# A change to a kernel

A Trainium2 kernel in raw Bass. Each change is traced through the code before it is run; then its result is given, and at the end why.

## The inputs

From the reference program:

~~~python
kernel_name = 'mk_adaln_attn_ffn_d2_seqx_r4_9a46e1'
~~~

The reference program's inputs, by name, type and shape:

~~~text
x: float32 [8, 512, 256]
cond_512: float32 [8, 128]
itok_BxS_0_999: int32 [8, 512]
itok_BxS_0_4: int32 [8, 512]
cond_64: float32 [8, 64]
fside_Bx32_0: float32 [8, 32]
mask_BxS_ik0: int32 [8, 512]
L0_cond_k_aff_w: float32 [256, 128]
L0_cond_k_aff_b: float32 [256]
L0_cond_k_w: float32 [256, 256]
L0_cond_k_b: float32 [256]
L0_cond_o_aff_w: float32 [256, 128]
L0_cond_o_aff_b: float32 [256]
L0_cond_o_w: float32 [256, 256]
L0_cond_o_b: float32 [256]
L0_attn_w_qkv: float32 [768, 256]
L0_attn_b_qkv: float32 [768]
L0_attn_w1_write: float32 [64, 256]
L0_attn_w2_write: float32 [64, 256]
L0_attn_w1_read: float32 [64, 256]
L0_attn_w2_read: float32 [64, 256]
L0_attn_w_out: float32 [256, 256]
L0_attn_b_out: float32 [256]
L0_attn_decay_logits: float32 [16]
L0_attn_bias_scale: float32 [16]
L0_cond2_pw_g: float32 [250, 256]
L0_cond2_pw_b: float32 [250, 256]
L0_cond2_cp_g: float32 [5, 256]
L0_cond2_cp_b: float32 [5, 256]
L0_cond2_tm_g: float32 [5, 256]
L0_cond2_tm_b: float32 [5, 256]
L0_cond2_ms_g: float32 [3, 256]
L0_cond2_ms_b: float32 [3, 256]
L0_cond2_mem_W1: float32 [128, 256]
L0_cond2_mem_b1: float32 [256]
L0_cond2_mem_W2: float32 [256, 256]
L0_cond2_mem_b2: float32 [256]
L0_cond2_mem_g: float32 [256]
L0_cond2_mem_be: float32 [256]
L0_cond2_noi_W1: float32 [64, 256]
L0_cond2_noi_b1: float32 [256]
L0_cond2_noi_W2: float32 [256, 256]
L0_cond2_noi_b2: float32 [256]
L0_cond2_noi_g: float32 [256]
L0_cond2_noi_be: float32 [256]
L0_cond2_res_W1: float32 [32, 256]
L0_cond2_res_b1: float32 [256]
L0_cond2_res_W2: float32 [256, 256]
L0_cond2_res_b2: float32 [256]
L0_cond2_res_g: float32 [256]
L0_cond2_res_be: float32 [256]
L0_cond2_int_W1: float32 [1536, 256]
L0_cond2_int_b1: float32 [256]
L0_cond2_int_W2: float32 [256, 256]
L0_cond2_int_b2: float32 [256]
L0_cond2_int_g: float32 [256]
L0_cond2_int_be: float32 [256]
L0_cond2_aw: float32 [6]
L0_ffn_Wr: float32 [256, 8]
L0_ffn_br: float32 [8]
L0_ffn_W1: float32 [8, 256, 1024]
L0_ffn_b1: float32 [8, 1024]
L0_ffn_W2: float32 [8, 1024, 256]
L0_ffn_b2: float32 [8, 256]
L1_cond_down_project: float32 [256, 64]
L1_cond_down_gamma: float32 [128, 64]
L1_cond_down_beta: float32 [128, 64]
L1_cond_up_project: float32 [64, 256]
L1_cond_up_gamma: float32 [128, 256]
L1_cond_up_beta: float32 [128, 256]
L1_attn_Wq: float32 [256, 256]
L1_attn_bq: float32 [256]
L1_attn_Wk: float32 [256, 256]
L1_attn_bk: float32 [256]
L1_attn_Wv: float32 [256, 256]
L1_attn_bv: float32 [256]
L1_attn_Wo: float32 [256, 256]
L1_attn_bo: float32 [256]
L1_attn_orf: float32 [64, 16]
L1_cond2_W_dec: float32 [128, 7710]
L1_cond2_b_dec: float32 [7710]
L1_cond2_V: float32 [30, 256]
L1_ffn_weight_q: int8 [256, 256]
L1_ffn_weight_scale: float32 [256]
L1_ffn_bias: float32 [256]
~~~

## The kernel

This version passes the check below. Parts that the changes do not touch are left out, as marked.

~~~python
from contextlib import ExitStack
import numpy as np
import concourse.bass as bass
from concourse import mybir
F32 = mybir.dt.float32
BF16 = mybir.dt.bfloat16
I32 = mybir.dt.int32
I8 = mybir.dt.int8
U32 = mybir.dt.uint32
ALU = mybir.AluOpType
ACT = mybir.ActivationFunctionType
X = mybir.AxisListType.X
P = 128
B, S, D = 8, 512, 256
T = S // P
K2 = D // P
H, DH = 16, 16
HG = 4
E, CAP, HID = 8, 80, 1024
SLOTS = E * CAP
ROWS = B * CAP
ST = ROWS // P
KH = HID // P
M = 64
LN_EPS = 1e-5
MASKED = 1.0e30
LARGE = 3.0e38
ROUND = 12582912.0
NOFF = 6
KR = 30
# ... lines 31 to 33 left out
AT = {"var1": -5, "z": -4, "h1": -3, "h1b": 0, "var2": 1, "kx": 0, "h2": 3,
      "x": -5, "kxmm": -4, "t": 1, "h": 8, "s": 12, "u": 15, "y": 21, "f": 27, "pos": 36,
      "pair": 3, "full": 18, "turn1": 55}
def offsets(fields):
    out, at = {}, 0
    for name, n in fields:
        out[name] = (at, at + n)
        at += n
    return out, at
def spread(ap, at, n, step=0):
    dims = [list(d) for d in ap.ap]
    dims.insert(at, [step, n])
    return bass.AP(ap.tensor, ap.offset, dims)
def program(nc, a, out, scratch_kind="Internal", parts="ABC"):
    R0, n0 = offsets(ROWS0)
    R1, n1 = offsets(ROWS1)
    x1_d = nc.dram_tensor("x1_d", [B, P, T, D], F32, kind=scratch_kind).ap()
    gate_d = nc.dram_tensor("gate_d", [B, P, 4 * T], F32, kind=scratch_kind).ap()
    buf_d = nc.dram_tensor("buf_d", [E * ROWS + 2 * S, D], F32, kind=scratch_kind).ap()
    y_d = nc.dram_tensor("y_d", [E * ROWS, D], F32, kind=scratch_kind).ap()
    prow_d = nc.dram_tensor("prow_d", [B, 2 * D + 2 * M + 2 * D], F32, kind=scratch_kind).ap()
    wdec_d = nc.dram_tensor("wdec_d", [B, P, K2, D], F32, kind=scratch_kind).ap()
    PR = {"demk": (0, D), "dg": (D, D + M), "db": (D + M, D + 2 * M), "ug": (D + 2 * M, 2 * D + 2 * M),
          "ub": (2 * D + 2 * M, 3 * D + 2 * M), "bias": (3 * D + 2 * M, 4 * D + 2 * M)}
    top = ExitStack()
    with top:
        def sb_in(ctx, name, shape, dt=F32):
            return ctx.enter_context(nc.sbuf_tensor(name, shape, dt))
        bank = [top.enter_context(nc.psum_tensor(f"bank{i}", [P, 512], F32)) for i in range(8)]
        ident = sb_in(top, "ident", [P, P])
        pcol = sb_in(top, "pcol", [P, B, 8])
        eps_ln = sb_in(top, "eps_ln", [P, 2])
        class Sems:
            def __init__(self, ctx, prefix):
                self.ctx, self.prefix, self.by = ctx, prefix, {}
            def __call__(self, name):
                if name not in self.by:
                    self.by[name] = self.ctx.enter_context(nc.semaphore(f"{self.prefix}_{name}"))
                return self.by[name]
            def clear(self):
                nums = [s.num for s in self.by.values()]
                nc.all_engine_barrier(sems_to_clear=range(min(nums), max(nums) + 1))
        def chain_of(eng, sem):
            n = [0]
            def done(ins):
                n[0] += 1
                ins.then_inc(sem, 1)
                return n[0]
            def settle():
                eng.wait_ge(sem, n[0])
            return done, settle
        if True:
            l0 = ExitStack()
            with l0:
# ... lines 88 to 99 left out
                negb = sb("negb", [P, P], BF16)
                identb = sb("identb", [P, P], BF16)
# ... lines 102 to 111 left out
                with st:
# ... lines 113 to 148 left out
                    NG = 4
# ... lines 150 to 154 left out
                    UT_BANK = (0, 1, 2, 7)
                    sctx = ExitStack()
                    with sctx:
                        s = Sems(sctx, "s0")
                        with nc.Block() as block:
# ... lines 160 to 199 left out
                            def _(pool):
                                pool.memset(zero[:], 0.0).then_inc(s("zero_ok"), 1)
                                pool.memset(ones[:], 1.0).then_inc(s("ones_ok"), 1)
                                pool.memset(eps_ln[:, 0:1], LN_EPS).then_inc(s("ones_ok"), 1)
                                pool.memset(eps_ln[:, 1:2], 1e-8).then_inc(s("ones_ok"), 1)
                            @block.tensor
                            def _(pe):
# ... lines 207 to 251 left out
                                pe.wait_ge(s("ut_ok"), NG)
                                pe.matmul(bank[7][0:B, 0:D], ul[:, :], vv[:, :], start=True, stop=True).then_inc(s("brow_mm"), 1)
                                for n in range(B * K2):
                                    if n >= 3:
# ... lines 256 to 279 left out
                            def _(act):
# ... lines 281 to 305 left out
                                for g in range(NG):
                                    act.wait_ge(s("ut_mm"), g + 1)
                                    act.copy(ut[:, g, :], bank[UT_BANK[g]][0:KR, :]).then_inc(s("ut_ok"), 1)
                                act.wait_ge(s("mvar"), 1)
                                act.activation(mmv[:, :, 2:3], mmv[:, :, 1:2], ACT.Sqrt, bias=eps_ln[0:B, 0:1]).then_inc(s("msd"), 1)
# ... lines 311 to 435 left out
                NPR = 4
# ... lines 437 to 439 left out
                qT = sb("qT", [P, HG, S])
                NKB = 4 * (T - 1) + T + 1
                kk = sb("kk", [P, HG, NKB * P])
                def blocks(g, at, n):
                    ap = kk[:, g, at * P:(at + 1) * P]
                    return ap if n == 1 else bass.AP(ap.tensor, ap.offset, [list(ap.ap[0]), [(T + 1) * P, n], list(ap.ap[-1])])
                tiles_of = lambda src, n: src[:, 0:P] if n == 1 else src[:, 0:n * P].rearrange("p (n k) -> p n k", k=P)
                KEYS = ((0, 4, 4), (1, 4, 3), (4, 3, 0), (8, 2, 1), (12, 1, 2))
# ... lines 448 to 470 left out
                pe8 = sb("pe8", [P, 8, T, E])
                picks = sb("picks", [P, T, E], BF16)
                sm = sb("sm", [P, 16, T])
                gi = sb("gi", [P, 4, T])
                sx = sb("sx", [P, 3, 2, T])
                sidx = sb("sidx", [P, 2, T], I32)
                units = [(2 * (2 * d + x) + c, i) for d in range(H // 4) for i in (3, 0, 2, 1) for c in range(2) for x in range(2)]
                N = len(units)
                long_before = [sum(i == T - 1 for _, i in units[0:u]) for u in range(N)]
                QK_BANK = (4, 5, 0, 1)
                PARTS = ((0, 5), (5, 9))
                SIDE = (6, 7)
                def iteration(b1, b2, b3):
                    lctx = ExitStack()
                    with lctx:
                        s = Sems(lctx, "a")
                        def started(*streams):
                            return [[g, next(g)] for g in streams]
                        def advance(streams, slot):
                            for pair in streams:
                                while pair[1] is not None and pair[1] <= slot:
                                    pair[1] = next(pair[0], None)
                        def interleave(unit, streams):
                            for u in range(0, N, 2):
                                if b2 is not None:
                                    unit(u)
                                advance(streams, u)
                                advance(streams, u + 1)
                            assert all(due is None for _, due in streams)
                        with nc.Block() as block:
                            @block.sync
                            def _(sp):
                                if b1 is not None:
                                    sp.dma_start(xT, a["xT"][b1].rearrange("p m s -> p m s")).then_inc(s("x_in"), 16)
                                    sp.dma_start(demk, spread(prow_d[b1, 0:D], 0, P)).then_inc(s("x_in"), 16)
# ... lines 506 to 511 left out
                                if b2 is not None:
                                    sp.dma_start(xN[:], a["xN"][b2]).then_inc(s("xn_in"), 16)
                                if b3 is not None:
                                    sp.wait_ge(s("sidx_ok"), 1)
# ... lines 516 to 523 left out
                                def gather(src, dst, k):
                                    for t in range(T):
                                        if k:
                                            pool.wait_ge(s(f"gath{t}"), 16 * k)
                                        pool.indirect_dma_start(
                                            out=dst[:, t, :], out_offset=None, in_=src,
                                            in_offset=bass.IndirectOffsetOnAxis(ap=ids[:, k * T + t:k * T + t + 1].bitcast(U32), axis=0))\
                                            .then_inc(s(f"gath{t}"), 16)
# ... lines 532 to 547 left out
                                def products(t):
                                    for n, (lo, hi) in enumerate(PARTS):
                                        if t:
                                            pool.wait_ge(s("sc_low"), 2 * (t - 1) + n + 1)
                                        pool.tensor_tensor(prod[:, lo:hi], spread(kx[:, t, 0:D], 1, hi - lo),
                                                           spread(kx[:, t, DH * lo:DH * lo + D], 1, hi - lo, DH), ALU.mult)\
                                            .then_inc(s("prod_ok"), 1)
# ... lines 555 to 610 left out
                            def _(pe):
# ... lines 612 to 692 left out
                                def project_lines():
                                    pe.wait_ge(s("c0_ok"), 1)
                                    for t in range(T):
                                        for lo, hi, at in ((0, 448, now), (448, 512, before)):
                                            for m in range(K2):
                                                mm = pe.matmul(bank[t][:, lo:hi], at(m, t), wvl[:, m, lo:hi],
                                                               start=(m == 0), stop=(m == K2 - 1))
                                        mm.then_inc(s("vl_mm"), 1)
                                def project():
                                    for t in range(T):
                                        if t >= 2:
                                            pe.wait_ge(s("vl_ok"), t - 1)
                                        for m in range(K2):
                                            mm = pe.matmul(bank[QK_BANK[t]][:], now(m, t), wqk[:, m, :], start=(m == 0), stop=(m == K2 - 1))
                                        mm.then_inc(s("qk_mm"), 1)
                                def turn_features():
                                    pe.wait_ge(s("vl_ok"), T)
                                    pe.wait_ge(s("qk_ok"), 1)
                                    pe.wait_ge(s("pad_ok"), 1)
                                    for g in range(HG):
                                        for side in range(2):
                                            n = 2 * g + side
                                            if g >= 2:
                                                pe.wait_ge(s(f"qkT_ok{g % 2}"), side + 1)
                                            for t in range(T):
                                                src = qk[:, t, side, HG * g:HG * g + HG, :].rearrange("p h r -> p (h r)")
                                                mm = pe.transpose(bank[n % 4][:, t * P:(t + 1) * P], src, ident[:])
                                            mm.then_inc(s("qkT_mm"), 1)
                                    pe.wait_ge(s("qkT_ok0"), 4)
                                    pe.wait_ge(s("qkT_ok1"), 4)
                                    pe.wait_ge(s("v_ok"), 1)
                                    pe.wait_ge(s("gap_ok"), 1)
                                def row_of(u):
                                    return units[u][0] // HG, 32 * (units[u][0] % HG)
                                def incidence(u):
                                    i = units[u][1]
                                    g, r = row_of(u)
                                    k = long_before[u]
                                    if k >= 2:
                                        pe.wait_ge(s("inc_used"), k - 1)
                                    if k % 2:
                                        pe.wait_ge(s("inc_mm"), k)
                                    if u == N // 2 + 4 * T:
                                        pe.wait_ge(s("att_ok"), 1)
                                    pe.matmul(bank[2][:, (k % 2) * P:(k % 2 + 1) * P], qT[r:r + 32, g, i * P:(i + 1) * P],
                                              kk[r:r + 32, g, (NKB - 1) * P:NKB * P], start=True, stop=True)\
                                        .then_inc(s("inc_mm"), 1)
                                def logits(u):
                                    i = units[u][1]
                                    g, r = row_of(u)
                                    n = min(i + 2, T) * P
                                    pe.matmul(bank[u % 2][:, 0:n], qT[r:r + 32, g, i * P:(i + 1) * P],
                                              kk[r:r + 32, g, T * i * P:T * i * P + n], start=True, stop=False)
                                def mask(u):
                                    i = units[u][1]
                                    pe.matmul(bank[u % 2][:, i * P:(i + 1) * P], identb[:], negb[:], start=False, stop=True)\
                                        .then_inc(s("score_mm"), 1)
                                def scores(u):
                                    if u >= 2:
                                        pe.wait_ge(s("max_ok"), u)
                                    if units[u][1] == T - 1:
                                        incidence(u)
                                    logits(u)
                                    logits(u + 1)
                                    if units[u][1] == T - 1:
                                        incidence(u + 1)
                                    mask(u)
                                    mask(u + 1)
                                def turn(u):
                                    h, i = units[u]
                                    pe.wait_ge(s("exp_ok"), u + 1)
                                    if u >= 2:
                                        pe.wait_ge(s("prT_ok"), u - 1)
                                    for j in range(i + 1):
                                        mm = pe.transpose(bank[3 + u % 2][:, j * P:(j + 1) * P], pr[:, u % NPR, j * P:(j + 1) * P], ident[:])
                                    mm.then_inc(s("turn_mm"), 1)
                                def values(u):
                                    i = units[u][1]
                                    pe.wait_ge(s("prT_ok"), u + 2)
                                    if u == N // 2:
                                        pe.wait_ge(s("raw_ok"), 1)
                                    for j in range(i + 1):
                                        for x in range(2):
                                            p, c = units[u + x][0] // 2, units[u + x][0] % 2
                                            r = 32 * (p % HG)
                                            mm = pe.matmul(bank[5][r:r + 32, i * P:(i + 1) * P], vp[:, j, p, DH * c:DH * c + 2 * DH],
                                                           prT[:, (u + x) % 3, j * P:(j + 1) * P], start=(c == 0 and j == 0), stop=(c == 1 and j == i))
                                    mm.then_inc(s("val_mm"), 1)
                                def turn_sums(c):
                                    pe.wait_ge(s("rinv_ok"), c + 1)
                                    pe.wait_ge(s("inc_used"), H // 2 + 4 if c == 0 else H)
                                    for t in range(T):
                                        mm = pe.transpose(bank[2][0:H // 2, t * P:(t + 1) * P], rinv[:, t, 8 * c:8 * c + 8], ident[:])
                                    mm.then_inc(s("rT_mm"), 1)
                                def broadcast_sums(c):
                                    pe.wait_ge(s("rT_ok"), c + 1)
                                    pe.matmul(bank[2][:], sel[:], rT, start=True, stop=True).then_inc(s("rb_mm"), 1)
                                def unit(u):
                                    if u + 2 < N:
                                        scores(u + 2)
                                    turn(u)
                                    turn(u + 1)
                                    if u:
                                        values(u - 2)
                                    if u == N // 2 + 4:
                                        turn_sums(0)
                                    if u == N // 2 + 6:
                                        broadcast_sums(0)
                                side = started(*[g() for g, on in ((router_stream, b3), (token_stream, b1)) if on is not None])
                                if b2 is not None:
                                    project_lines()
                                    project()
                                advance(side, AT["kxmm"])
                                if b2 is not None:
                                    turn_features()
                                    scores(0)
                                interleave(unit, side)
                                if b2 is not None:
                                    turn_sums(1)
                                    values(N - 2)
                                    broadcast_sums(1)
                                    pe.wait_ge(s("att_ok"), 2)
                                    for c in range(2):
                                        for t in (2 * c, 2 * c + 1):
                                            for m in range(K2):
                                                mm = pe.matmul(bank[c][:, (t % 2) * D:(t % 2 + 1) * D], aT2[:, m, t * P:(t + 1) * P],
# ... lines 819 to 821 left out
                            def _(act):
                                done, settle = chain_of(act, s("act_own"))
                                def token_stream():
                                    yield AT["kx"]
                                    act.wait_ge(s("kx_half"), 1)
                                    act.copy(kx[:, :, D:2 * D], kx[:, :, 0:D]).then_inc(s("kx_dup"), 1)
                                    yield AT["full"] + 2
                                    act.wait_ge(s("ex_in"), 1)
                                    act.activation(ex[:], ex[:], ACT.Exp, scale=0.25).then_inc(s("ex_ok"), 1)
                                    yield AT["turn1"] + 1
                                    for m in range(K2):
                                        act.wait_ge(s("aT_mm"), m + 1)
                                        act.copy(aT1[:, m, :], bank[SIDE[m]][:]).then_inc(s("aT_ok"), 1)
                                    yield AT["turn1"] + 3
                                    act.wait_ge(s("wk_ok"), 1)
# ... lines 837 to 842 left out
                                def router_stream():
                                    sd = lambda n: act.activation(mv[:, :, 2:3], mv[:, :, 1:2], ACT.Sqrt, bias=eps_ln[:, 0:1])\
                                        .then_inc(s(f"sd{n}"), 1)
                                    def out_of_bank(n):
                                        for m in range(K2):
                                            act.wait_ge(s("cat_mm"), 2 * n + m + 1)
                                            act.copy(cat[:, 2 * n + m, :], bank[SIDE[m]][:]).then_inc(s("cat_ok"), 1)
                                    yield AT["x"]
                                    act.wait_ge(s("var1"), 1)
# ... lines 852 to 871 left out
                                    for m in range(K2):
                                        act.wait_ge(s("fT_mm"), m + 1)
                                        act.copy(hT[:, m, :], bank[SIDE[m]][:]).then_inc(s("fT_ok"), 1)
                                    yield AT["f"] + 4
                                    act.wait_ge(s("re_in"), 1)
                                    act.activation(pe8[:, 0], pe8[:, 0], ACT.Exp).then_inc(s("re_ok"), 1)
                                def exps(u):
                                    h, i = units[u]
                                    n = (i + 1) * P
                                    act.wait_ge(s("max_ok"), u + 1)
                                    act.activation(pr[:, u % NPR, 0:n], pr[:, u % NPR, 0:n], ACT.Exp, scale=-1.0, bias=nmin[:, u % 4:u % 4 + 1],
                                                   accum_out=rsum[:, i, h:h + 1]).then_inc(s("exp_ok"), 1)
                                def turned(u):
                                    n = (units[u][1] + 1) * P
                                    act.wait_ge(s("turn_mm"), u + 1)
                                    if u >= 3:
                                        act.wait_ge(s("val_mm"), (u - 3) // 2 + 1)
                                    act.copy(prT[:, u % 3, 0:n], bank[3 + u % 2][:, 0:n]).then_inc(s("prT_ok"), 1)
                                def raw_out(c):
                                    act.wait_ge(s("val_mm"), (c + 1) * N // 4)
                                    act.copy(aT2[:, c, :], bank[5][:]).then_inc(s("raw_ok"), 1)
                                def sums_out(c):
                                    act.wait_ge(s("rT_mm"), c + 1)
                                    act.copy(rT, bank[2][0:H // 2, :]).then_inc(s("rT_ok"), 1)
                                def unit(u):
                                    for x in (u, u + 1):
                                        if x + 2 < N:
                                            exps(x + 2)
                                        turned(x)
                                    if u == N // 2:
                                        raw_out(0)
                                    if u == N // 2 + 4:
                                        sums_out(0)
                                side = started(*[g() for g, on in ((router_stream, b3), (token_stream, b1)) if on is not None])
                                advance(side, AT["x"])
                                if b2 is not None:
                                    for t in range(T):
                                        act.wait_ge(s("vl_mm"), t + 1)
                                        bl = bank[t]
                                        act.copy(bass.AP(vp, v_of(t, 0).offset, [list(v_of(t, 0).ap[0]), [3 * DH, H // 2], [2 * DH, 2], [1, DH]]),
                                                 bl[:, 0:D].rearrange("p (n c d) -> p n c d", c=2, d=DH))
                                        for dst, src in ((0, D), (64, D + 192), (128, D + 64)):
# ... lines 914 to 919 left out
                                    for g in (0, 2):
                                        act.wait_ge(s("qkT_mm"), 2 * g + 1)
                                        act.copy(qT[:, g, :], bank[(2 * g) % 4][:]).then_inc(s("qkT_ok0"), 1)
                                        act.wait_ge(s("qkT_mm"), 2 * g + 2)
                                        src = bank[(2 * g + 1) % 4]
                                        for at, n, v in KEYS:
                                            last = act.activation(blocks(g, at, n), tiles_of(src, n), ACT.Copy, scale=fack[:, g, v:v + 1])
                                        last.then_inc(s("qkT_ok0"), 1)
                                advance(side, -1)
                                if b2 is not None:
                                    exps(0)
                                    exps(1)
                                interleave(unit, side)
                                if b2 is not None:
                                    sums_out(1)
                                    raw_out(1)
                            @block.vector
                            def _(dve):
                                done, settle = chain_of(dve, s("dve_own"))
                                def token_weights():
                                    done(dve.tensor_copy(pc1[:], pcol[:, b1, :]))
                                    settle()
                                    for m in range(K2):
                                        done(dve.tensor_scalar(wk[:, m, :], kow[:, 0, m, :], pc1[:, m:m + 1], None, ALU.mult))
                                        dve.tensor_scalar(wo[:, m, :], kow[:, 1, m, :], pc1[:, 2 + m:3 + m], None, ALU.mult)
                                    settle()
                                    dve.wait_ge(s("x_in"), 32)
                                    dve.tensor_tensor(wk, wk, spread(demk, 1, K2), ALU.mult).then_inc(s("wk_ok"), 1)
# ... lines 948 to 988 left out
                                def moments(src, var):
                                    for t in range(T):
                                        done(dve.bn_stats(stat[:, t, :], src[:, t, :]))
                                    settle()
                                    for t in range(T):
                                        last = dve.bn_aggr(mv[:, t, 0:2], stat[:, t, :])
                                    last.then_inc(s(var), 1)
                                def normed(dst, src, sd, ready=None):
                                    dve.wait_ge(s(sd), 1)
                                    done(dve.reciprocal(mv[:, :, 3:4], mv[:, :, 2:3]))
                                    settle()
                                    for t in range(T):
                                        ins = dve.tensor_scalar(dst[:, t, :], src[:, t, :], mv[:, t, 0:1], mv[:, t, 3:4],
                                                                ALU.subtract, ALU.mult)
                                        ins.then_inc(s(ready), 1) if ready else done(ins)
                                    if ready:
                                        dve.wait_ge(s(ready), T)
                                    else:
                                        settle()
                                def affine(dst, src, gain, off, second, ready):
                                    done(dve.tensor_tensor(dst[:], src, gain, ALU.mult))
                                    yield second
                                    settle()
                                    dve.tensor_tensor(dst[:], dst[:], off, ALU.add).then_inc(s(ready), 1)
                                    dve.wait_ge(s(ready), 1)
# ... lines 1014 to 1093 left out
                                def features():
# ... lines 1095 to 1131 left out
                                    for g in (1, 3):
                                        dve.wait_ge(s("qkT_mm"), 2 * g + 1)
                                        dve.tensor_copy(qT[:, g, :], bank[(2 * g) % 4][:]).then_inc(s("qkT_ok1"), 1)
                                        dve.wait_ge(s("qkT_mm"), 2 * g + 2)
                                        src = bank[(2 * g + 1) % 4]
# ... lines 1137 to 1139 left out
                                def invert(c):
                                    dve.wait_ge(s("exp_ok"), (c + 1) * N // 2)
                                    dve.reciprocal(rinv[:, :, 8 * c:8 * c + 8], rsum[:, :, 8 * c:8 * c + 8]).then_inc(s("rinv_ok"), 1)
                                def divide(c):
                                    dve.wait_ge(s("raw_ok"), c + 1)
                                    dve.wait_ge(s("rb_mm"), c + 1)
                                    dve.tensor_tensor(aT2[:, c, :], aT2[:, c, :], bank[2][:], ALU.mult).then_inc(s("att_ok"), 1)
                                def biases(u):
                                    i = units[u][1]
                                    n = (i + 1) * P
                                    dve.wait_ge(s("score_mm"), u + 2)
                                    for x in range(2):
                                        h, lg = units[u + x][0], bank[(u + x) % 2]
                                        db = dpad[:, x * T * P:x * T * P + P]
                                        if i == T - 1:
                                            k = long_before[u + x] % 2
                                            dve.tensor_tensor(db, bank[2][:, k * P:(k + 1) * P], wdiag[:, h, :], ALU.mult).then_inc(s("inc_used"), 1)
                                        else:
                                            dve.tensor_tensor(db, lg[:, n:n + P], wdiag[:, h, :], ALU.mult).then_inc(s("db_ok"), 1)
                                    tiled = lambda ap: ap.rearrange("p (j k) -> p j k", k=P)
                                    for x in range(2):
                                        lg, dst = bank[(u + x) % 2], pr[:, (u + x) % NPR, 0:n]
                                        if i == T - 1:
                                            dve.wait_ge(s("inc_used"), long_before[u + x] + 1)
                                        else:
                                            dve.wait_ge(s("db_ok"), u + x - long_before[u + x] + 1)
                                        if u + x >= NPR:
                                            dve.wait_ge(s("turn_mm"), u + x - NPR + 1)
                                        add = dpad[:, (T - i) * P:(T + 1) * P] if x else tiled(dpad[:, 0:n])[:, ::-1]
                                        dve.tensor_tensor_reduce(dst if x else tiled(dst), lg[:, 0:n] if x else tiled(lg[:, 0:n]), add, 1.0, LARGE,
                                                                 ALU.add, ALU.min, nmin[:, (u + x) % 4:(u + x) % 4 + 1]).then_inc(s("max_ok"), 1)
                                def unit(u):
                                    if u + 2 < N:
                                        biases(u + 2)
                                    if u == N // 2:
                                        invert(0)
                                    if u == N // 2 + 6:
                                        divide(0)
# ... lines 1178 to 1207 left out
        def expert_loop():
            ctx = ExitStack()
            with ctx:
# ... lines 1211 to 1219 left out
                W = ROWS // 2
                if True:
                    sctx = ExitStack()
                    with sctx:
                        s = Sems(sctx, "e")
                        with nc.Block() as block:
                            @block.sync
                            def _(sp):
                                def store(k):
                                    sp.dma_start(y_d.rearrange("(e t p) d -> e p t d", p=P, t=ST)[k], yy[:, k % 2])\
                                        .then_inc(s(f"y_out{k % 2}"), 16)
# ... lines 1231 to 1247 left out
                            def _(pe):
                                def turned(k):
                                    pe.wait_ge(s(f"w1_in{k % 2}"), 48 * (k // 2 + 1))
                                    for t in range(ST):
                                        for m in range(K2):
                                            dst = bank[m][:, t * P:(t + 1) * P] if t < 4 else bank[2][:, m * P:(m + 1) * P]
                                            mm = pe.transpose(dst, er[:, k % 2, t, m * P:(m + 1) * P], ident[:])
                                    mm.then_inc(s("ebT_mm"), 1)
# ... lines 1256 to 1279 left out
                            def _(act):
                                for k in range(E):
                                    act.wait_ge(s(f"w1_in{k % 2}"), 48 * (k // 2 + 1))
                                    if k:
                                        act.wait_ge(s("y_mm"), ST * k)
                                    for n in range(2 * KH):
                                        act.wait_ge(s("h_mm"), k * 2 * KH + n + 1)
                                        act.activation(hid[:, n // 2, (n % 2) * W:(n % 2 + 1) * W], bank[n % 4][:, 0:W], ACT.Relu,
                                                       bias=eb1[:, k % 2, n // 2:n // 2 + 1]).then_inc(s("h_ok"), 1)
                            @block.vector
                            def _(dve):
                                def rows_out(k):
                                    dve.wait_ge(s("ebT_mm"), k + 1)
                                    for m in range(K2):
                                        dve.tensor_copy(eb[:, k % 2, m, 0:4 * P], bank[m][:]).then_inc(s("ebT_ok"), 1)
                                    dve.tensor_copy(eb[:, k % 2, :, 4 * P:5 * P], bank[2][:, 0:2 * P].rearrange("p (m r) -> p m r", m=K2))\
                                        .then_inc(s("ebT_ok"), 1)
# ... lines 1297 to 1313 left out
ST_IN, ST_DN, ST_UP, ST_QK = range(4)
ST_V, ST_KF = ST_QK + 2, ST_QK + 3
POOL_KF = (0, 2, 3, 5, 7)
QK_OUT = (2, 3, 0, 1, 2, 3)
ST_KV, ST_KVT, ST_O, ST_OT, ST_X3, ST_X3T, ST_Y, ST_Q, ST_ACC, STAGES = range(ST_KF + 4, ST_KF + 14)
def layer1(nc, a, out, bank, ident, sb_in, Sems, chain_of, x1_d, gate_d, y_d, prow_d, wdec_d, PR, R1, n1):
    NP = H // 2
    V1 = DH + 1
    l1 = ExitStack()
    with l1:
# ... lines 1324 to 1337 left out
        identb = sb("identb1", [P, P], BF16)
        row = lambda f: rows[:, R1[f][0]:R1[f][1]]
        LANES = 2
# ... lines 1341 to 1359 left out
        def in_stages(s, program):
            live = [program(n, lane_bufs[n], lambda name, n=n: s(f"{name}_{n}")) for n in range(LANES)]
            due = [next(g) for g in live]
            for stage in range(STAGES):
                for n, g in enumerate(live):
                    while due[n] is not None and due[n] <= stage:
                        due[n] = next(g, None)
            assert due == [None] * LANES
        def fetch_rows(sp, v, s, b):
            sp.dma_start(v["gi"][:].rearrange("p k t -> p (k t)"), gate_d[b]).then_inc(s("gi_in"), 16)
            sp.dma_start(v["x2"], x1_d[b]).then_inc(s("x_in"), 16)
        def row_numbers(dve, v, s):
            dve.wait_ge(s("gi_in"), 16)
            dve.tensor_copy(v["gidx"][:], v["gi"][:, 2:4, :]).then_inc(s("idx_ok"), 1)
        def gather_rows(pool, v, s):
            pool.wait_ge(s("idx_ok"), 1)
            for k in range(2):
                for t in range(T):
                    pool.indirect_dma_start(out=v["yg"][:, k, t, :], out_offset=None, in_=y_d,
                                            in_offset=bass.IndirectOffsetOnAxis(ap=v["gidx"][:, k, t:t + 1].bitcast(U32), axis=0))\
                        .then_inc(s(f"y_in{k}{t}"), 16)
        def gathered(pool, s):
            for k in range(2):
                for t in range(T):
                    pool.wait_ge(s(f"y_in{k}{t}"), 16)
                    pool.dma_reset(range(s(f"y_in{k}{t}").num, s(f"y_in{k}{t}").num + 1))
        def combine(dve, v, s):
            dve.wait_ge(s("x_in"), 16)
            for k in range(2):
                for t in range(T):
                    dve.wait_ge(s(f"y_in{k}{t}"), 16)
                    if k:
                        dve.wait_ge(s("x2_sum"), t + 1)
                    dve.scalar_tensor_tensor(v["x2"][:, t, :], v["yg"][:, k, t, :], v["gi"][:, k, t:t + 1], v["x2"][:, t, :],
                                             ALU.mult, ALU.add).then_inc(s("x2_sum"), 1)
        sctx = ExitStack()
        with sctx:
# ... lines 1397 to 1400 left out
                def _(sp):
                    for n in range(LANES):
                        fetch_rows(sp, lane_bufs[n], lane_sems[n], n)
                    loads = [(dup, "dup"), (upp, "upp"), (wqs, "wqs"), (wkv, "wkv"), (wo1, "wo1"), (qscol, "qscol"), (kcol, "kcol"), (orfk, "orfk"),
                             (nrmk, "nrmk"), (orfq, "orfq"), (identb, "identb"), (wq8, "wq8")]
                    for dst, name in loads:
                        sp.dma_start(dst[:], a[name]).then_inc(s("load"), 16)
                    sp.dma_start(rows[:], spread(a["rows1"], 0, P)).then_inc(s("load"), 16)
                    sp.wait_ge(s("load"), 16 * (len(loads) + 1))
                @block.gpsimd
                def _(pool):
                    for n in range(LANES):
                        gather_rows(pool, lane_bufs[n], lane_sems[n])
                    for n in range(LANES):
                        gathered(pool, lane_sems[n])
                @block.vector
                def _(dve):
                    for n in range(LANES):
                        row_numbers(dve, lane_bufs[n], lane_sems[n])
                    dve.wait_ge(s("load"), 16 * 13)
                    dve.tensor_copy(wqb[:], wq8[:].bitcast(I8)).then_inc(s("w_ok"), 1)
                    for w in (orfk[:], orfq[0:32, 0, :], orfq[64:96, 1, :]):
                        dve.tensor_scalar(w, w, 0.5, None, ALU.mult).then_inc(s("w_ok"), 1)
                    for n in range(LANES):
                        combine(dve, lane_bufs[n], lane_sems[n])
            s.clear()
        def body(b2, more):
            sctx = ExitStack()
            with sctx:
                s = Sems(sctx, "c")
                with nc.Block() as block:
                    @block.sync
                    def _(sp):
# ... lines 1434 to 1444 left out
                        for n, v in enumerate(lane_bufs):
                            sp.wait_ge(s(f"fin_{n}"), 1)
                            sp.dma_start(out[LANES * b2 + n].rearrange("(t p) d -> p t d", p=P), v["fo"]).then_inc(s(f"out_{n}"), 16)
                        for n in range(LANES):
                            sp.wait_ge(s(f"out_{n}"), 16)
# ... lines 1450 to 1472 left out
                    def _(pe):
                        def lane(n, v, s):
                            bk = v["bank"]
                            def transposes(src, name, eye=ident, of=lambda b: b[:]):
                                for m in range(K2):
                                    for t in range(T):
                                        mm = pe.transpose(of(bk[m])[:, t * P:(t + 1) * P], src[:, t, m * P:(m + 1) * P], eye[:])
                                    mm.then_inc(s(name), 1)
                            def tokens_major(lhs, w, name):
                                for t in range(T):
                                    for m in range(K2):
                                        mm = pe.matmul(bk[2 + t // 2][:, (t % 2) * D:(t % 2 + 1) * D], lhs[:, m, t * P:(t + 1) * P], w[:, m, :],
                                                       start=(m == 0), stop=(m == K2 - 1))
                                mm.then_inc(s(name), 1)
# ... lines 1487 to 1496 left out
                            for m in range(K2):
                                pe.matmul(bk[m][:], v["wup"][:, m * P:(m + 1) * P], v["dT"][:], start=True, stop=True).then_inc(s("up_mm"), 1)
                            yield ST_QK
                            pe.wait_ge(s("hc_ok"), 2)
# ... lines 1501 to 1520 left out
                            for i in range(8):
# ... lines 1522 to 1532 left out
                                dst = bk[(2, 0)[i % 2]][:]
                                pe.matmul(dst, orfq[:, i % 2, :], v["qs"][:, i // 2, :], start=True, stop=True).then_inc(s("qf_mm"), 1)
                            yield ST_KV
                            pe.wait_ge(s("kf_ok"), len(POOL_KF))
# ... lines 1537 to 1576 left out
                    def _(act):
                        def lane(n, v, s):
                            bk = v["bank"]
                            yield ST_IN
                            for m in range(K2):
                                act.wait_ge(s("xT_mm"), m + 1)
                                act.copy(v["xT"][:, m, :], bk[m][:]).then_inc(s("xT_ok"), 1)
                            yield ST_DN
                            act.wait_ge(s("dn_mm"), 1)
# ... lines 1586 to 1604 left out
                            for m in range(K2):
                                act.wait_ge(s("oT_mm"), m + 1)
                                act.copy(v["xT"][:, m, :], bk[m][:]).then_inc(s("oT_ok"), 1)
                            yield ST_X3T
                            for m in range(K2):
                                act.wait_ge(s("x3T_mm"), m + 1)
                                act.copy(v["hcT"][:, m, :], bk[m][:]).then_inc(s("x3T_ok"), 1)
                            yield ST_Q
                            for m in range(K2):
                                act.wait_ge(s("qbT_mm"), m + 1)
                                act.copy(v["qbT"][:, m, :], bk[m][:].bitcast(BF16)[:, 0:S]).then_inc(s("qbT_ok"), 1)
                        in_stages(s, lane)
                    @block.vector
# ... lines 1618 to 1726 left out
    def tiles(w):
        return w.reshape(-1, P, w.shape[1]).transpose(1, 0, 2)
    def padded(w, rows=P):
        o = np.zeros((rows,) + w.shape[1:], w.dtype)
        o[:w.shape[0]] = w
        return o
# ... lines 1733 to 1818 left out
def kernel(**inputs):
    import concourse.bacc as bacc
    from concourse.bass_utils import run_bass_kernel_spmd
    nc = bacc.Bacc("TRN2", target_bir_lowering=False, num_devices=1)
    arrays = {f"in_{k}": v for k, v in layouts({k: np.asarray(v) for k, v in inputs.items()}).items()}
    a = {k[3:]: nc.dram_tensor(k, v.shape, mybir.dt.from_np(v.dtype), kind="ExternalInput").ap() for k, v in arrays.items()}
    out = nc.dram_tensor("out_0", (B, S, D), F32, kind="ExternalOutput").ap()
    program(nc, a, out)
    r = run_bass_kernel_spmd(nc, [arrays], core_ids=[0])
    return r.results[0]["out_0"]
~~~

## The check

Each version is built for the chip and then run in the instruction-level simulator with its race detector on. The run must end, and the outputs must be finite and agree with the reference within bounds. A version can fail by a data race, a semaphore race, a deadlock, NaN or inf, wrong values, a read of memory that it has not written, or a refusal by the build. The simulator fills memory that was never written with NaN and refuses most reads of bytes that still belong to an earlier tile.

## Change 1, to the kernel above

~~~diff
--- before.py
+++ after.py
@@ -474,6 +474,8 @@
                 gi = sb("gi", [P, 4, T])
                 sx = sb("sx", [P, 3, 2, T])
                 sidx = sb("sidx", [P, 2, T], I32)
+                ROT = (0, 1, 3, 4)
+                rot = lambda u: bank[ROT[u % 4]]
                 units = [(2 * (2 * d + x) + c, i) for d in range(H // 4) for i in (3, 0, 2, 1) for c in range(2) for x in range(2)]
                 N = len(units)
                 long_before = [sum(i == T - 1 for _, i in units[0:u]) for u in range(N)]
@@ -490,12 +492,14 @@
                             for pair in streams:
                                 while pair[1] is not None and pair[1] <= slot:
                                     pair[1] = next(pair[0], None)
-                        def interleave(unit, streams):
+                        def interleave(unit, streams, unit_end=lambda u: None):
                             for u in range(0, N, 2):
                                 if b2 is not None:
                                     unit(u)
                                 advance(streams, u)
                                 advance(streams, u + 1)
+                                if b2 is not None:
+                                    unit_end(u)
                             assert all(due is None for _, due in streams)
                         with nc.Block() as block:
                             @block.sync
@@ -741,15 +745,15 @@
                                     i = units[u][1]
                                     g, r = row_of(u)
                                     n = min(i + 2, T) * P
-                                    pe.matmul(bank[u % 2][:, 0:n], qT[r:r + 32, g, i * P:(i + 1) * P],
+                                    pe.matmul(rot(u)[:, 0:n], qT[r:r + 32, g, i * P:(i + 1) * P],
                                               kk[r:r + 32, g, T * i * P:T * i * P + n], start=True, stop=False)
                                 def mask(u):
                                     i = units[u][1]
-                                    pe.matmul(bank[u % 2][:, i * P:(i + 1) * P], identb[:], negb[:], start=False, stop=True)\
+                                    pe.matmul(rot(u)[:, i * P:(i + 1) * P], identb[:], negb[:], start=False, stop=True)\
                                         .then_inc(s("score_mm"), 1)
                                 def scores(u):
-                                    if u >= 2:
-                                        pe.wait_ge(s("max_ok"), u)
+                                    if u >= 4:
+                                        pe.wait_ge(s("prT_ok"), u - 2)
                                     if units[u][1] == T - 1:
                                         incidence(u)
                                     logits(u)
@@ -761,10 +765,8 @@
                                 def turn(u):
                                     h, i = units[u]
                                     pe.wait_ge(s("exp_ok"), u + 1)
-                                    if u >= 2:
-                                        pe.wait_ge(s("prT_ok"), u - 1)
                                     for j in range(i + 1):
-                                        mm = pe.transpose(bank[3 + u % 2][:, j * P:(j + 1) * P], pr[:, u % NPR, j * P:(j + 1) * P], ident[:])
+                                        mm = pe.transpose(rot(u)[:, j * P:(j + 1) * P], pr[:, u % NPR, j * P:(j + 1) * P], ident[:])
                                     mm.then_inc(s("turn_mm"), 1)
                                 def values(u):
                                     i = units[u][1]
@@ -788,12 +790,12 @@
                                     pe.wait_ge(s("rT_ok"), c + 1)
                                     pe.matmul(bank[2][:], sel[:], rT, start=True, stop=True).then_inc(s("rb_mm"), 1)
                                 def unit(u):
-                                    if u + 2 < N:
-                                        scores(u + 2)
                                     turn(u)
                                     turn(u + 1)
-                                    if u:
-                                        values(u - 2)
+                                def unit_end(u):
+                                    if u + 4 < N:
+                                        scores(u + 4)
+                                    values(u)
                                     if u == N // 2 + 4:
                                         turn_sums(0)
                                     if u == N // 2 + 6:
@@ -806,10 +808,10 @@
                                 if b2 is not None:
                                     turn_features()
                                     scores(0)
-                                interleave(unit, side)
+                                    scores(2)
+                                interleave(unit, side, unit_end)
                                 if b2 is not None:
                                     turn_sums(1)
-                                    values(N - 2)
                                     broadcast_sums(1)
                                     pe.wait_ge(s("att_ok"), 2)
                                     for c in range(2):
@@ -886,7 +888,7 @@
                                     act.wait_ge(s("turn_mm"), u + 1)
                                     if u >= 3:
                                         act.wait_ge(s("val_mm"), (u - 3) // 2 + 1)
-                                    act.copy(prT[:, u % 3, 0:n], bank[3 + u % 2][:, 0:n]).then_inc(s("prT_ok"), 1)
+                                    act.copy(prT[:, u % 3, 0:n], rot(u)[:, 0:n]).then_inc(s("prT_ok"), 1)
                                 def raw_out(c):
                                     act.wait_ge(s("val_mm"), (c + 1) * N // 4)
                                     act.copy(aT2[:, c, :], bank[5][:]).then_inc(s("raw_ok"), 1)
@@ -894,11 +896,11 @@
                                     act.wait_ge(s("rT_mm"), c + 1)
                                     act.copy(rT, bank[2][0:H // 2, :]).then_inc(s("rT_ok"), 1)
                                 def unit(u):
-                                    for x in (u, u + 1):
-                                        if x + 2 < N:
-                                            exps(x + 2)
-                                        turned(x)
-                                    if u == N // 2:
+                                    exps(u)
+                                    exps(u + 1)
+                                    turned(u)
+                                    turned(u + 1)
+                                    if u == N // 2 - 2:
                                         raw_out(0)
                                     if u == N // 2 + 4:
                                         sums_out(0)
@@ -926,9 +928,6 @@
                                             last = act.activation(blocks(g, at, n), tiles_of(src, n), ACT.Copy, scale=fack[:, g, v:v + 1])
                                         last.then_inc(s("qkT_ok0"), 1)
                                 advance(side, -1)
-                                if b2 is not None:
-                                    exps(0)
-                                    exps(1)
                                 interleave(unit, side)
                                 if b2 is not None:
                                     sums_out(1)
@@ -1149,7 +1148,7 @@
                                     n = (i + 1) * P
                                     dve.wait_ge(s("score_mm"), u + 2)
                                     for x in range(2):
-                                        h, lg = units[u + x][0], bank[(u + x) % 2]
+                                        h, lg = units[u + x][0], rot(u + x)
                                         db = dpad[:, x * T * P:x * T * P + P]
                                         if i == T - 1:
                                             k = long_before[u + x] % 2
@@ -1158,7 +1157,7 @@
                                             dve.tensor_tensor(db, lg[:, n:n + P], wdiag[:, h, :], ALU.mult).then_inc(s("db_ok"), 1)
                                     tiled = lambda ap: ap.rearrange("p (j k) -> p j k", k=P)
                                     for x in range(2):
-                                        lg, dst = bank[(u + x) % 2], pr[:, (u + x) % NPR, 0:n]
+                                        lg, dst = rot(u + x), pr[:, (u + x) % NPR, 0:n]
                                         if i == T - 1:
                                             dve.wait_ge(s("inc_used"), long_before[u + x] + 1)
                                         else:
~~~

### Trace

1. The hunks, in order.
- `ROT = (0, 1, 3, 4)`, `rot(u)`: one PSUM bank per unit, period 4.
- `interleave` gains `unit_end(u)`, called after both `advance` calls.
- `logits`, `mask`: `bank[u % 2]` becomes `rot(u)`. `scores`: the wait `max_ok >= u` (u >= 2) becomes `prT_ok >= u - 2` (u >= 4).
- `turn`: the wait `prT_ok >= u - 1` goes, and the target becomes `rot(u)`.
- PE `unit`: turns only. `unit_end`: `scores(u + 4)`, `values(u)`, `turn_sums(0)` at u = 36, `broadcast_sums(0)` at u = 38.
- PE prologue adds `scores(2)`, and the tail drops `values(N - 2)`.
- ACT `turned` reads `rot(u)`. ACT `unit`: two `exps`, two `turned`, `raw_out(0)` at u = 30. The prologue `exps(0)`, `exps(1)` go.
- DVE `biases` reads `rot(u + x)`.

2. Constants. N = 4·4·2·2 = 64. Each block of 16 units runs i = 3, 0, 2, 1, four units each. Long units (i = 3) are 0-3, 16-19, 32-35, 48-51, with k = `long_before` 0-3, 4-7, 8-11, 12-15. PE order: scores(0), scores(2), then per even u: turn(u), turn(u+1), side streams, scores(u+4), values(u). DVE `unit(u)` runs `biases(u + 2)`; its prologue with `biases(0)` is not printed.

3. Life of `rot(u)`. `logits`/`mask` write it and raise `score_mm`; `biases(u)` waits `score_mm >= u + 2`, both masks of the pair. Can `turn(u)` overwrite logits that DVE still reads? It waits `exp_ok >= u + 1`; `exps(u)` waits `max_ok >= u + 1`, raised by the `tensor_tensor_reduce` that last reads `lg`, itself behind the `db_ok` wait for the earlier read of `lg[:, n:n + P]`. Closed. `turned(u)` waits `turn_mm >= u + 1`. Reuse: `scores(4)` writes banks 0 and 1 after `prT_ok >= 2`, that is turned(0), turned(1). `scores(62)` writes banks 3 and 4 after `prT_ok >= 60`, turned(58) and turned(59). This also replaces the wait removed from `turn`.

4. First use of banks 3 and 4 by `scores(2)`, which has no wait of its own. `turn_features` ends with `qkT_ok0 >= 4` and `qkT_ok1 >= 4`, covering reads of banks 0-3. Bank 4 is `QK_BANK[0]`; its reader is not printed, and `turn_features` waits `qk_ok >= 1` before.

5. `nmin` and `pr`, four slots. `biases(4)` overwrites `nmin[:, 0]` and `pr[:, 0]` after `turn_mm >= 1`; turn(0) followed `exp_ok >= 1`. Ordered. `prT` slot u % 3: turned(3) waits `val_mm >= 1`, values(0), which needs only `prT_ok >= 2`. turned(63) waits `val_mm >= 31`, values(60). No cycle.

6. Bank 2 halves in `incidence`. scores(2): k = 2 waits `inc_used >= 1`, k = 3 waits `inc_used >= 2` and `inc_mm >= 3`. `biases(0)` gives both increments after `score_mm >= 2`, so these pass. Is writing half 0 after `inc_used >= 1` now beside DVE's read of half 1? The Trainium skill, "PSUM — Partial Sum Buffer", states that two engines on one bank and quadrant collide even at disjoint columns. Before the change `scores(2)` waited `max_ok >= 2`, which lies after `inc_used >= 2` in `biases(0)`. That wait is gone. Now `incidence(2)` writes `bank[2][:, 0:128]` after `inc_used >= 1`, while the second `tensor_tensor` of `biases(0)` reads `bank[2][:, 128:256]`, all 128 partitions, with nothing between them. A bank conflict is possible here, at disjoint addresses. For scores(18), `prT_ok >= 16` covers turned(15) only, and k = 6 waits `inc_used >= 5`, the first read of `biases(16)`: the same overlap, repeated at 34 and 50. It arises only when the matmul overlaps that one DVE read in time, and the bytes themselves do not overlap.

7. `raw_out(0)` at ACT unit(30) waits `val_mm >= 16`, values(30) in PE `unit_end(30)`. That needs `prT_ok >= 32`, given just before, and scores(34) ahead of it: `prT_ok >= 32`, `inc_used >= 9, 10` from `biases(32)` in DVE unit(30). `biases(32)` waits `score_mm >= 34` (scores(32), `unit_end(28)`) and `turn_mm >= 30`. All reachable. values(32) waits `raw_ok >= 1`, satisfied.

8. `turn_sums(0)` in `unit_end(36)` waits `rinv_ok >= 1` (`invert(0)` in DVE unit(32), `exp_ok >= 32`) and `inc_used >= 12` (`biases(34)`, DVE unit(32)). Both come. ACT `sums_out(0)` in unit(36) waits `rT_mm >= 1` after turned(37). PE before it: scores(40) needs `prT_ok >= 38`, values(36) the same, both given. The PE side streams at slots 36, 37 also stand before it; these lines of router_stream and token_stream are left out.

9. `divide(0)` in DVE unit(38) waits `rb_mm >= 1`, after `biases(40)`. `biases(40)` waits `score_mm >= 42` (scores(40), `unit_end(36)`) and `turn_mm >= 38`. `broadcast_sums(0)` now sits in `unit_end(38)` behind turn(38), turn(39) (`max_ok >= 40` from `biases(38)`, DVE unit(36)), scores(42) and values(38), which need `prT_ok >= 40`. ACT unit(38) follows `sums_out(0)`. No printed wait closes a cycle.

10. `att_ok`. `incidence(48)` is in scores(48), `unit_end(44)`, and waits `att_ok >= 1` from `divide(0)`: earlier, and it keeps the broadcast in bank 2 until it is read. The last long units before are 32-35, issued before `turn_sums(0)`. Closed.

11. Tail. `unit_end(62)` runs values(62), so `val_mm` reaches 32 for `raw_out(1)`. `turn_sums(1)` waits `rinv_ok >= 2`, `inc_used >= 16`. The output matmuls into banks 0 and 1 follow `prT_ok >= 64` in values(62), so `turned` has read them.

12. Accumulation bits. `logits` starts with `start=True`, `mask` adds on columns it wrote; the pair uses two banks, and no transpose enters the bank between them. The two `logits` of a pair use different row groups and different banks. Bank 5: values order is unchanged, c = 0 pair then c = 1 pair per i.

13. Side streams. On PE, scores(u+4) and values(u) now follow the side work of slots u, u+1. A cycle could come from a PE side step at slot u+1 or lower waiting on ACT or DVE side work placed after something that needs `unit_end(u)`. ACT unit(u+2) has turned(u+3), which needs values(u); ACT side steps at slot u+2 come after. At u = 30, 36 ACT blocks earlier, before its slots u, u+1, and DVE at u = 38. The printed ACT yields are 0, 20, 31, 56, 58; `re_ok` at slot 31 follows `raw_out(0)`, and its waiter is not printed. The PE waits are unseen, so no deadlock is shown.

14. Weighing. Counts and address-level orderings close. The one fault that the printed lines show is step 6: with `max_ok >= u` removed, the matmul of `incidence(2)` into bank 2 is unordered against DVE's read of the other half. It is met early, in the first iteration with b2, and four times per iteration, ahead of any side-stream deadlock, which is unproven. The run may still pass if disjoint columns are not flagged. The forecast is a PSUM bank conflict.

Verdict before the run: it fails with a data race (chance of passing: 36 in 100).

### Result

The version failed with a data race.

~~~text
PsumBankConflict: PSUM bank conflict (core 0): PE WRITE(bank2) and the earlier DVE READ(bank2) both use PSUM bank 2, partitions 0-31, and nothing orders them: the earlier instruction is DVE instruction #167 and engine PE is only synchronized with DVE instructions through #166.
Prior Instruction I-1931 : DVE TensorTensor out=[dt.float32@att_buf_set+4096:[[4352, 128], [1, 128]]] in=[dt.float32@bank2_set+128:[[512, 128], [1, 128]], dt.float32@wdiag_set+256:[[2048, 128], [1, 128]]] op=AluOpType.mult  update:S[a_inc_used]++1
Current Instruction I-840 :  PE Matmult wait:S[a_inc_used]>=1 out=[dt.float32@bank2_set:[[512, 128], [1, 128]]] in=[dt.float32@kk_set+280576:[[8704, 32], [1, 128]], dt.float32@qT_set+65920:[[2048, 32], [1, 128]]] start_tensor_calc=True stop_tensor_calc=True tile_size=(32, 128) tile_position=(32, 0)  update:S[a_inc_mm]++1
~~~

## Trying a fix

Step 6 found it. The PE write to bank2 that waits `inc_used >= 1` is `incidence(2)`, k = 2; DVE #167 is the second read in `biases(0)`, at +128. Even k must wait for k reads. The removed `max_ok >= u` wait also ordered the reuse of `dpad`, so `biases` now waits for its own reduces.

~~~diff
--- before.py
+++ after.py
@@ -734,5 +734,5 @@
                                     k = long_before[u]
                                     if k >= 2:
-                                        pe.wait_ge(s("inc_used"), k - 1)
+                                        pe.wait_ge(s("inc_used"), k - k % 2)
                                     if k % 2:
                                         pe.wait_ge(s("inc_mm"), k)
@@ -1148,4 +1148,6 @@
                                     n = (i + 1) * P
                                     dve.wait_ge(s("score_mm"), u + 2)
+                                    if u:
+                                        dve.wait_ge(s("max_ok"), u)
                                     for x in range(2):
                                         h, lg = units[u + x][0], rot(u + x)
~~~

For k = 2, 6, 10, 14 the PE now waits for 2, 6, 10, 14 reads, all from earlier `biases` whose scores are already issued; odd k keeps its count. At `biases(u)` the DVE has issued exactly u reduces, so its wait ends. Neither wait closes a cycle. What remains is a fault the first one hid, above all a side stream or a left-out reader of bank 4. Chance of passing: 77 in 100.

The patched version passed the check.

The run confirms that the two hunks together pass; the patched version was not run on a chip. The even-k wait cures the fault and asks for no more reads than the bank needs. It gives up the overlap of `incidence(2)` with the second read of `biases(0)`. The `max_ok` wait in `biases` orders only DVE behind its own reduces; no run tested it alone, so its need is not proven. The printed lines show no other place to mend.

## Why change 1 failed

The deciding rule comes from the Trainium skill, "PSUM — Partial Sum Buffer": two engines on one bank and 32-partition quadrant collide even at disjoint columns. Before the change `scores(2)` first waited `max_ok >= 2`, which lies behind both reads of the pair, so the weak `k - 1` did no harm.

On a chip the fault would show whenever the two overlap in time: the page reports `PSUM_COLLISION`, status 1004 and wrong data for the colliding reader (not run on a chip).

The trace in hindsight. Step 6 decided it and holds. It also says the conflict "arises only when the matmul overlaps that one DVE read in time", and step 14 says the run "may still pass if disjoint columns are not flagged". The first holds for a collision on a chip. The check asks for more: its message names two accesses to disjoint columns of one bank and objects that nothing orders them, without saying that they overlapped in time. The repeats at scores(18), 34 and 50 follow from the code (waits 5, 9, 13) but were not reached by a run.

Step 14 says that "address-level orderings close", but no step looked at `dpad`: in the printed lines of the failing version only DVE program order keeps `biases(2)` from rewriting it before the reduces of `biases(0)` have read it. Whether the checker would have flagged that is not shown, since the patched version has both hunks.

Step 4 says that `scores(2)` has no wait of its own. It has: `incidence(2)`, its first call, waits `inc_used >= 1`, as step 6 says.

Step 13's list of printed ACT yields omits `yield AT["x"]`, slot -5, which runs before `interleave`. Steps 2, 4, 8 and 13 rested on left-out lines. The patch touches no side stream, so the pass dismisses the deadlock doubt of step 13 for the patched version in the simulator.

To carry over. When a change moves matmuls earlier or replaces a broad wait, list every PSUM bank and every buffer that the old wait also guarded. Where two halves of one bank alternate between TensorE writes and VectorE reads, and both use the same quadrants, the matmul must be ordered against the reads of both halves, not only its own. It waits for the reads whose data is already in the bank. A read that itself waits for this matmul is ordered already, and waiting for it would deadlock: `incidence(3)` waits for two reads, not three.
